# A change to a kernel

A Trainium2 kernel in raw Bass. Each change is traced through the code before it is run; then its result is given, and at the end why.

## The inputs

From the reference program:

~~~python
kernel_name = 'mk_xattn_ffn_d1_seqx_r4_30f332'
~~~

The reference program's inputs, by name, type and shape:

~~~text
x: float32 [8, 100, 256]
ctx_1024: float32 [8, 361, 256]
L0_xattn_Wq: float32 [256, 256]
L0_xattn_bq: float32 [256]
L0_xattn_Wk: float32 [256, 256]
L0_xattn_bk: float32 [256]
L0_xattn_Wv: float32 [256, 256]
L0_xattn_bv: float32 [256]
L0_xattn_Wo: float32 [256, 256]
L0_xattn_bo: float32 [256]
L0_ffn_router_w: float32 [256, 8]
L0_ffn_expert_bias: float32 [8]
L0_ffn_w1: float32 [8, 256, 256]
L0_ffn_w2: float32 [8, 256, 256]
L0_ffn_w3: float32 [8, 256, 256]
L0_ffn_sw1: float32 [256, 256]
L0_ffn_sw2: float32 [256, 256]
L0_ffn_sw3: float32 [256, 256]
~~~

## The kernel

This version passes the check below. Parts that the changes do not touch are left out, as marked.

~~~python
from contextlib import ExitStack
from typing import Any, NamedTuple
import numpy as np
import concourse.bass as bass
from concourse import mybir
F32 = mybir.dt.float32
F32R = mybir.dt.float32r
BF16 = mybir.dt.bfloat16
I32 = mybir.dt.int32
U32 = mybir.dt.uint32
ACT = mybir.ActivationFunctionType
ALU = mybir.AluOpType
AX_X = mybir.AxisListType.X
P = 128
BANK = 512
EPS = 1e-5
PARTS = 3
RUNS = [(0, 3, 0), (1, 3, 48), (2, 1, 99)]
PASSES = [(0, 0), (1, 0), (0, 1)]
FIRST = 16512
class Step(NamedTuple):
    pair: Any
    odd: int
    @property
    def n(self):
        return 2 * self.pair + self.odd
    def plus(self, k):
        return Step(self.pair + (self.odd + k) // 2, (self.odd + k) % 2)
def at(n):
    return Step(n // 2, n % 2)
def row(ap, n):
    return ap[bass.ds(n, 1)].rearrange("a r c -> (a r) c")
def row_of(ap, n):
    return ap[bass.ds(n, 1)].rearrange("a c -> (a c)")
def wait_count(eng, sem, count):
    if isinstance(count, int) and count <= 0:
        return
    eng.wait_ge(sem, count)
def xattn_ffn(nc, x, ctx_in, wq, bq, wk, bk, wv, bv, wo, bo, router_w, expert_bias,
              w1, w2, w3, sw1, sw2, sw3, out):
    B, SQ, D = x.shape
    SK = ctx_in.shape[1]
    H = 16
    HD = D // H
    E, _, F = w1.shape
    KC = D // P
    FC = F // P
    TC = (SK + P - 1) // P
    SKP = TC * P
    LAST = SK - (TC - 1) * P
    SKE = SK + SK % 2
    HG = 4
    G = H // HG
    GQ = HG * SQ
    COPIES = sum(k for _, k, _ in RUNS)
    ROWS = COPIES * HD + PARTS
    ONES = 96
    NT = B * SQ
    HALF = NT // 2
    HB = B // 2
    HM = H // KC
    SCALE = HD ** -0.5
    S_BANKS = TC
    TOPK = 2
    BLOCKS = (TOPK * NT + E * (P - 1)) // P
    VK = 8
    VB = E * VK
    UP = KC * 2 * F
    EW = 2 * UP + KC * 2 * D
    IDTOP = 4095
    FAR = 64
    XG, XB, YB = 8, 3, 4
    with ExitStack() as ctx:
        def place(offset, name, shape, dt=F32):
            return nc.alloc_sbuf_tensor_at(name, shape, dt, offset=offset)
        SIZE = {F32: 4, F32R: 4, I32: 4, U32: 4, BF16: 2}
        top = [FIRST]
        def take(size):
            top[0] += (size + 31) // 32 * 32
            return top[0] - (size + 31) // 32 * 32
        def sb(name, shape, dt=F32):
            size = SIZE[dt]
            for n in shape[1:]:
                size *= n
            return place(take(size), name, shape, dt)
        def sem(name):
            return ctx.enter_context(nc.semaphore(name))
        ONE = 4 * EW
# ... lines 89 to 106 left out
        select = place(middle + 2 * H * HALF, "select", [P, PARTS, HM, ROWS + 1], BF16)
        kp_ahead = place(middle + 2 * H * HALF + 2 * PARTS * HM * (ROWS + 1), "kp_ahead", [P, KC, PARTS, SKE], BF16)
        cx = [place(middle + 2 * ONE + i * 4 * TC * D, f"cx{i}", [P, TC, D]) for i in range(2)]
        kf = place(middle + 2 * ONE + 8 * TC * D, "kf", [P, KC, SKE])
# ... lines 111 to 131 left out
        kr = place(kr_at, "kr", [P, KC, SKE])
        kp = place(kr_at + 2912, "kp", [P, KC, PARTS, SKE], BF16)
        place_onehot = place(kr_at, "place_onehot", [SQ, B * TOPK, P], BF16)
        logitsT = place(kr_at + 4096, "logitsT", [E, NT])
# ... lines 136 to 185 left out
        slot_run = sb("slot_run", [SQ, B, TOPK], I32)
        slot_block = sb("slot_block", [SQ, B, TOPK])
        ids_i = sb("ids_i", [SQ, B, TOPK], I32)
        id_bits = sb("id_bits", [SQ, B, TOPK, 2], I32)
        id_part = sb("id_part", [SQ, B, TOPK, 2])
        count_i = sb("count_i", [P, P], I32)
        count_f = sb("count_f", [P, P])
        earlier = sb("earlier", [SQ, SQ], BF16)
        ones = sb("ones", [SQ, P], BF16)
        start_i = sb("start_i", [P, E, VK], I32)
        starts = sb("starts", [P, E, VK])
        before_v = sb("before_v", [P, VB])
        used = sb("used", [P, VB])
        used_before = sb("used_before", [P, VB])
        block_at = sb("block_at", [P, 1])
        block_id = sb("block_id", [P, BLOCKS])
        id_scale = sb("id_scale", [P, 1])
        part_i = sb("part_i", [P, 1], I32)
        run_i = sb("run_i", [P, 1], I32)
        run_of = sb("run_of", [P, 1])
        same_v = sb("same_v", [P, VB])
        expert_i = sb("expert_i", [P, 1], I32)
        expert_of = sb("expert_of", [P, 1])
        table = sb("table", [P, BLOCKS])
        idsT = sb("idsT", [P, P])
        row_out = sb("row_out", [P, BLOCKS], I32)
        row_in = sb("row_in", [P, BLOCKS], I32)
        block_expert = sb("block_expert", [1, BLOCKS], I32)
        table_seen = sb("table_seen", [1, 2])
        q_dram = nc.dram_tensor("q_parts", [PARTS, D, NT], BF16, kind="Internal").ap()
        xn_dram = nc.dram_tensor("xn_rows", [NT, D], F32, kind="Internal").ap()
        y_dram = nc.dram_tensor("expert_rows", [NT * TOPK, D], F32, kind="Internal").ap()
        k_dram = [nc.dram_tensor(f"k_parts{i}", [KC, PARTS, HD, HM, SKE], BF16, kind="Internal").ap() for i in range(3)]
        bank = [ctx.enter_context(nc.psum_tensor(f"bank{i}", [P, BANK], F32)) for i in range(8)]
        s_bank = bank[0:3]
        o_bank = bank[3]
        m_bank = bank[4:6]
        MID = range(5, 13)
        max_banks = [4 + h % 2 for h in range(MID.start)]
        max_banks += [(5, 7, 4)[(h - MID.start) % 3] for h in MID]
        max_banks += [4 + (h - MID.stop) % 2 for h in range(MID.stop, H)]
        first_max_banks = [2 + h % 2 for h in range(H)]
        second_max_banks = [4 + h % 2 for h in range(H)]
        first_mt_bank, *mt_bank = [b[ONES:ONES + PARTS, 0:HM * SQ // 2].bitcast(BF16) for b in (bank[1], bank[7], bank[0])]
        g_bank = bank[6:8]
        x2_bank = [(bank[4][:, 0:HALF], bank[5][:, 0:HALF]),
                   (bank[4][:, 0:2 * SQ], bank[4][:, 2 * SQ:4 * SQ]),
                   (bank[4][:, 0:SQ], bank[4][:, SQ:2 * SQ]),
                   (bank[6][:, 0:SQ], bank[6][:, SQ:2 * SQ])]
        logits_bank = [bank[6][0:E, 0:HALF], bank[5][0:E, 0:2 * SQ], bank[7][0:E, 0:2 * SQ]]
        lg_bank = bank[7][0:SQ, 256:256 + HB * E]
        rank_bank = bank[7][0:SQ, 320:320 + HB * E]
        count_bank = bank[3][:, 0:E]
        ids_bank = bank[6][:, 0:P]
        rows_bank = bank[7][:, 448:448 + BLOCKS]
        expert_bank = bank[7][0:1, 480:480 + BLOCKS]
        u_bank = bank[0:2]
        y_bank = bank[2:4]
        ht_bank = bank[4:6]
        xt_bank = bank[6:8]
        s_ones = sem("ident_base")
        s_ident = sem("ident_ready")
        s_const = sem("consts_ready")
        s_kones = sem("k_stack_ones")
        s_bk_mm = sem("k_bias_reordered")
        s_bk = sem("k_bias_ready")
        s_reorder = sem("reordering_ready")
        s_noshift = sem("shift_rows_zeroed")
        s_qcut = sem("query_cut_chain")
        s_step = sem("shift_chain")
        s_nrm = sem("norm_chain")
        s_apart = sem("wait_apart")
        s_iota = sem("iota_ready")
        d_x = [sem(f"x_in{i}") for i in range(3)]
        d_wkv = [sem("wk_in"), sem("wv_in")]
        d_wq = sem("wq_in")
        d_bias = sem("bias_in")
        d_late = sem("late_consts_in")
        s_wkv_hi = sem("wkv_hi_ready")
        s_wkv_lo = sem("wkv_lo_ready")
        s_vec = sem("vector_chain")
        s_gp = sem("pool_chain")
        s_var = sem("var_ready")
        s_rstd = sem("rstd_ready")
        s_xn = sem("xn_ready")
        s_xt_mm = sem("xn_transposed")
        s_xt = sem("xnT_ready")
        s_q_mm = sem("q_projected")
        s_qf = sem("qf_ready")
        s_qp = sem("q_parts_ready")
        d_q = [sem(f"q_parts_stored{i}") for i in range(2)]
        s_noshift_first = sem("first_shift_rows_zeroed")
        s_sel_zero = sem("select_zeroed")
        s_select = sem("select_ready")
        s_sel_mm = sem("first_stack_selected")
        s_sel_ev = sem("first_stack_evacuated")
        d_qst = [sem(f"q_stack_in{i}") for i in range(2)]
        d_cx = [sem(f"ctx_in{i}") for i in range(2)]
        s_ct_mm = sem("ctx_transposed")
        s_ct_hi = sem("ctxT_hi_ready")
        s_ct_lo = sem("ctxT_lo_ready")
        s_k_mm = sem("k_projected")
        s_k_ev = sem("k_evacuated")
        s_v_mm = sem("v_projected")
        s_v_ev = sem("v_evacuated")
        s_kp = sem("k_parts_ready")
        d_k = [sem(f"k_parts_stored_m{m}") for m in range(KC)]
        d_kst = [[sem(f"k_stack{i}_in_m{m}") for m in range(KC)] for i in range(2)]
        s_bv = sem("bv_spread")
        s_bias_mm = sem("bv_times_wo_done")
        s_bias = sem("output_bias_ready")
        s_m_mm = sem("max_scores_done")
        s_m_rd = sem("max_reduced")
        s_mp = sem("shift_parts_ready")
        s_mt_mm = sem("shift_transposed")
        s_mt_ev = sem("shift_evacuated")
        s_s_mm = sem("scores_done")
        s_exp = sem("exp_done")
        s_pv = sem("pv_done")
        s_sums = sem("sums_evacuated")
        s_sums_mm = sem("sums_transposed")
        s_norm = sem("heads_normalised")
        s_ht_mm = sem("heads_transposed")
        s_ht = sem("headsT_ready")
        s_o_mm = sem("attn_out_done")
        s_o_ev = sem("attn_out_added")
        s_xn2 = sem("xn2_ready")
        s_x2_mm = sem("xn2_transposed")
        s_x2_hi = sem("xn2T_hi_ready")
        s_x2_lo = sem("xn2T_lo_ready")
        s_rw_hi = sem("router_w_hi_ready")
        s_rw_lo = sem("router_w_lo_ready")
        s_lt_mm = sem("logitsT_done")
        s_lt = sem("logitsT_ready")
        s_lg_mm = sem("logits_done")
        s_lg = sem("logits_shifted")
        s_ex = sem("router_exp_done")
        s_chosen = sem("experts_chosen")
        s_csum = sem("chosen_summed")
        s_rank_mm = sem("ranks_done")
        s_count_mm = sem("counts_done")
        s_onehot = sem("onehots_ready")
        s_ids_mm = sem("ids_done")
        s_ids = sem("ids_evacuated")
        s_table = sem("table_ready")
        s_rows_mm = sem("rows_done")
        s_rows = sem("rows_ready")
        s_expert = sem("block_experts_ready")
        s_rconst = sem("router_consts_ready")
        d_xn = sem("xn_rows_stored")
        d_w = [sem(f"w_in{i}") for i in range(E + 1)]
        s_w_hi = sem("w_hi_ready")
        s_w_hi_act = sem("w_hi_ready_by_act")
        s_w = sem("w_ready")
        d_g = [sem(f"rows_in{i}") for i in range(XG)]
        s_tx = sem("rows_transposed")
        s_xhi = sem("rowsT_hi_ready")
        s_xlo = sem("rowsT_lo_ready")
        s_up = sem("up_done")
        s_sil = sem("silu_done")
        s_h = sem("hidden_ready")
        s_th = sem("hidden_transposed")
        s_hhi = sem("hT_hi_ready")
        s_hlo = sem("hT_lo_ready")
        s_dn = sem("down_done")
        s_yc = sem("down_lo_evacuated")
        s_y = sem("y_ready")
        d_s = [sem(f"rows_out{i}") for i in range(YB)]
        d_yb = [sem(f"expert_rows_in{b}") for b in range(B)]
        s_first = sem("first_expert_added")
        s_acc = sem("y_added")
        d_out = sem("out_stored")
        LATE = 5
        def chunk_order(g):
            return [1, 2, 0] if g % G == 0 else [0, 1, 2]
        QUERIES = [range(1), range(1, HB), range(HB, B)]
        LN2 = [range(0, 2), range(2, HB), range(HB, B - 2), range(B - 2, B - 1), range(B - 1, B)]
        X2 = [range(HB), range(HB, B - 2), range(B - 2, B - 1), range(B - 1, B)]
        ROUTE = [range(HB), range(HB, B)]
        FRONT = 4
        units = [(0, b) for b in range(FRONT)] + [(1, r) for r in range(BLOCKS)] + [(0, b) for b in range(FRONT, B)]
        UNITS = len(units)
        LN2_HI_OF = [1, 1, 1, 1, 2, 2, 3, 4]
        EXP0 = S_BANKS
        PV0 = 2
        O0 = 2
        xnT_banks = (0, 2, 6)
        q_banks = (2, 0, 6)
        block = ctx.enter_context(nc.Block())
        def half_batches(half):
            return range(half * HB, half * HB + HB)
        def query_cols(g):
            return slice(QUERIES[g][0] * SQ, (QUERIES[g][-1] + 1) * SQ)
        def tokens(part, c, first, last):
            half = first // HALF
            return xT_part[half][part][:, c, first - half * HALF:last - half * HALF]
        def queries(b, first, last, heads):
            cols = slice(b.n % HB * SQ, (b.n % HB + 1) * SQ)
            return qst[b.n // HB][first:last, heads, cols]
        def kp_of(b):
            return kp_ahead if b.n == 1 else kp
        def kp_free(b):
            return 16 * (b.n - (b.n in (1, 2)))
        def shift_bank(b, m):
            return first_mt_bank if b.n == 0 and m == 0 else mt_bank[m]
        def wkv_columns(t, i, by):
            t = t[:, i, :, :].rearrange("p c n -> p (c n)")
            if i:
                return t
            order = "p (m h d) -> p m d h" if by == "h" else "p (m d h) -> p m d h"
            return t.rearrange(order, h=HM, d=HD)
        def weight_parts(e):
            w, raw = (ws, ws_raw) if e == E else (wb, wb_raw)
            i = 0 if e == E else e
            down = [t[:, i, 2 * UP:EW].rearrange("p (c k n) -> p c k n", c=FC, k=2) for t in (w, raw)]
            return ((w[:, i, 0:UP], w[:, i, UP:2 * UP], raw[:, i, UP:2 * UP]),
                    (down[0][:, :, 0, :], down[0][:, :, 1, :], down[1][:, :, 1, :]))
        @block.sync
        def _(sp):
            def load_ctx(b):
                wait_count(sp, s_ct_mm, KC * (b.n - 1))
                sp.dma_start(cx[b.odd][:, 0:TC - 1, :], row(ctx_in, b.n)[0:(TC - 1) * P, :].rearrange(
                    "(c p) d -> p c d", p=P)).then_inc(d_cx[b.odd], 16)
                sp.dma_start(cx[b.odd][0:LAST, TC - 1, :], row(ctx_in, b.n)[(TC - 1) * P:SK, :]).then_inc(d_cx[b.odd], 16)
            def store_k(b, m):
                sp.wait_ge(s_kp, KC * b.n + m + 1)
                sp.dma_start(k_dram[b.n % 3][m].rearrange("k d h t -> (d h) k t"), kp_of(b)[:, m, :, :]).then_inc(d_k[m], 16)
            def stack_k(b, m):
                sp.wait_ge(d_k[m], 16 * (b.n + 1))
                sp.sem_inc(s_apart, 1)
                if b.n >= 2:
                    sp.wait_ge(s_s_mm, TC * (G * (b.n - 2) + G // KC * (m + 1)))
                    sp.sem_inc(s_apart, 1)
                for _, parts, first in RUNS:
                    sp.dma_start(kst[b.odd][first:first + parts * HD, m * HM:(m + 1) * HM, :],
                                 k_dram[b.n % 3][m][0:parts].rearrange("k d h t -> (k d) h t")
                                 ).then_inc(d_kst[b.odd][m], 16)
            def store_q(half, m):
                cols = query_cols(half + 1)
                sp.wait_ge(s_qp, KC * (half + 1) + m + 1)
                sp.dma_start(q_dram[:, m * P:(m + 1) * P, cols].rearrange("q p t -> p q t"),
                             qp[:, :, m, cols]).then_inc(d_q[half], 16)
            def stack_q_parts(half):
                built = 0 if half else SQ
                cols = slice(half * HALF + built, (half + 1) * HALF)
                sp.wait_ge(d_q[half], 16 * KC)
                for part, copies, first in RUNS:
                    for k in range(copies):
                        sp.dma_start(qst[half][first + k * HD:first + (k + 1) * HD, :, built:HALF],
                                     q_dram[part, :, cols].rearrange("(h d) t -> d h t", d=HD)).then_inc(d_qst[half], 16)
            def load_weights(e):
                if e < 3:
                    sp.wait_ge(s_wkv_lo, 2)
                    sp.wait_ge(s_bias, 1)
                    sp.wait_ge(d_q[1], 16 * KC)
                elif e < 5:
                    sp.wait_ge(s_s_mm, TC * G * HB)
                elif e == 5:
                    sp.wait_ge(s_ct_mm, KC * B)
                    sp.wait_ge(s_kp, KC * B)
                elif e < E:
                    sp.wait_ge(s_s_mm, TC * G * (B - E + e + 1))
                raw, i = (ws_raw, 0) if e == E else (wb_raw, e)
                up_raw = raw[:, i, UP:2 * UP].rearrange("p (c w n) -> p c w n", c=KC, w=2)
                down_raw = raw[:, i, 2 * UP:EW].rearrange("p (c k n) -> p c k n", c=FC, k=2)
                first, second, third = (sw1, sw3, sw2) if e == E else (w1[e], w3[e], w2[e])
                for dst, w in ((up_raw[:, :, 0, :], first), (up_raw[:, :, 1, :], second), (down_raw[:, :, 1, :], third)):
                    sp.dma_start(dst, w.rearrange("(c p) n -> p c n", p=P)).then_inc(d_w[e], 16)
            def load_x(g):
                batches = slice(QUERIES[g][0], QUERIES[g][-1] + 1)
                for first, last in ((0, 96), (96, SQ)):
                    sp.dma_start(x_all[first:last, batches, :], x[batches, first:last, :].rearrange("b q d -> q b d")
                                 ).then_inc(d_x[g], 16)
            def store_rows(batches):
                first, last = batches[0], batches[-1] + 1
                sp.wait_ge(s_xn2, last)
                sp.dma_start(xn_dram[first * SQ:last * SQ, :].rearrange("(b q) d -> q b d", q=SQ),
                             xn[:, first:last, :]).then_inc(d_xn, 16)
            sp.dma_start(x_all[:, 0, :], x[0]).then_inc(d_x[0], 16)
            sp.dma_start(wkv_sb[:, 0, :, :], wk.rearrange("(c p) n -> p c n", p=P)).then_inc(d_wkv[0], 16)
            sp.wait_ge(s_const, 2)
            load_ctx(at(0))
            sp.dma_start(wq_sb[:, :, :], wq.rearrange("(c p) n -> p c n", p=P)).then_inc(d_wq, 16)
            sp.dma_start(bq_col[:, :], bq.rearrange("(c p) -> p c", p=P), allow_slow_non_contiguous=True).then_inc(d_bias, 16)
            sp.dma_start(bk_col[:, :], bk.rearrange("(c p) -> p c", p=P), allow_slow_non_contiguous=True).then_inc(d_bias, 16)
            load_ctx(at(1))
            load_x(1)
            sp.dma_start(wkv_sb[:, 1, :, :], wv.rearrange("(c p) n -> p c n", p=P)).then_inc(d_wkv[1], 16)
            load_ctx(at(2))
            load_x(2)
            sp.dma_start(wo_sb[:, :, :], wo.rearrange("(c p) n -> p c n", p=P)).then_inc(d_late, 16)
            sp.dma_start(bv_col[:, :], bv.rearrange("(c p) -> p c", p=P), allow_slow_non_contiguous=True).then_inc(d_late, 16)
            sp.dma_start(bo_rows[:, :], bo.partition_broadcast(SQ)).then_inc(d_late, 16)
            sp.dma_start(rw_sb[:, :, :], router_w.rearrange("(c p) e -> p c e", p=P)).then_inc(d_late, 16)
            sp.dma_start(eb_row[:, :], expert_bias.partition_broadcast(SQ)).then_inc(d_late, 16)
            load_ctx(at(3))
            sp.wait_ge(s_kones, 2)
            store_k(at(0), 0)
            stack_k(at(0), 0)
            store_k(at(0), 1)
            stack_k(at(0), 1)
            store_k(at(1), 0)
            store_q(0, 0)
            store_q(0, 1)
            store_k(at(1), 1)
            stack_q_parts(0)
            stack_k(at(1), 0)
            stack_k(at(1), 1)
            store_k(at(2), 0)
            store_k(at(2), 1)
            def iteration(i, weights):
                if i.n + 4 < B:
                    load_ctx(i.plus(4))
                if i.n == 1:
                    for m in range(KC):
                        store_q(1, m)
                stack_k(i.plus(2), 0)
                if i.n == 0:
                    stack_k(i.plus(2), 1)
                if i.n + 3 < B:
                    for m in range(KC):
                        store_k(i.plus(3), m)
                if i.n:
                    stack_k(i.plus(2), 1)
                if weights is not None:
                    load_weights(weights)
                if i.n == 1:
                    stack_q_parts(1)
            for n, e in enumerate((E, None, 0, 1, 2, 3)):
                iteration(at(n), e)
            load_weights(4)
            load_weights(5)
            store_rows(LN2[0])
            store_rows(LN2[1])
            load_weights(6)
            store_rows(LN2[2])
            store_rows(LN2[3])
            load_weights(7)
            store_rows(LN2[4])
            for i in range(YB):
                sp.wait_ge(d_s[i], 16 * (BLOCKS // YB))
            for b in range(B):
                sp.dma_start(yb[:, b, :, :], y_dram[b * SQ * TOPK:(b + 1) * SQ * TOPK, :].rearrange(
                    "(q k) d -> q k d", k=TOPK)).then_inc(d_yb[b], 16)
            for b in range(B):
                sp.wait_ge(s_acc, b + 1)
                sp.dma_start(out[b], x_all[:, b, :]).then_inc(d_out, 16)
            sp.wait_ge(d_out, 16 * B)
        @block.gpsimd
        def _(gp):
            gp.memset(ident[:, :], 0.0).then_inc(s_ones, 1)
            gp.memset(identb[:, :], 0.0).then_inc(s_ones, 1)
            gp.wait_ge(s_ones, 2)
            for t in (ident, identb):
                gp.affine_select(out=t[:, :], in_=t[:, :], compare_op=ALU.not_equal, fill=1.0, base=0,
                                 pattern=[[-1, P]], channel_multiplier=1).then_inc(s_ident, 1)
            gp.memset(half_neg[:, :], -0.5).then_inc(s_gp, 1)
            pair_of_ones = float(np.array([0x3F803F80], np.uint32).view(np.float32)[0])
            gp.wait_ge(s_gp, 1)
            def ones_rows(i):
                gp.memset(kst[i][ONES:ROWS, :, :].rearrange("r h t -> r (h t)").bitcast(F32), pair_of_ones).then_inc(s_kones, 1)
            def rstd_of(round_, batches):
                cols = slice(batches[0], batches[-1] + 1)
                gp.wait_ge(s_var, round_)
                gp.tensor_tensor(rstd[:, cols], var_eps[:, cols], half_neg[0:SQ, cols], ALU.pow).then_inc(s_rstd, 1)
            def cut_query(g, m):
                cols = query_cols(g)
                gp.wait_ge(s_qf, KC * g + m + 1)
                gp.tensor_tensor(qr[:, m, cols], qf[:, m, cols], qp[:, 0, m, cols], ALU.subtract).then_inc(s_qcut, 1)
                gp.wait_ge(s_qcut, 2 * m + 1)
                gp.tensor_copy(qp[:, 1, m, cols], qr[:, m, cols]).then_inc(s_qcut, 1)
                gp.wait_ge(s_qcut, 2 * m + 2)
                gp.tensor_tensor(qp[:, 2, m, cols], qr[:, m, cols], qp[:, 1, m, cols], ALU.subtract).then_inc(s_qp, 1)
            def numbers():
                gp.iota(count_i[:, :], pattern=[[1, P]], base=0, channel_multiplier=0).then_inc(s_iota, 1)
                gp.iota(start_i[:, :, :], pattern=[[0, E], [P, VK]], base=0, channel_multiplier=0).then_inc(s_iota, 1)
                gp.iota(part_i[:, :], pattern=[[0, 1]], base=0, channel_multiplier=1).then_inc(s_iota, 1)
                gp.iota(ids_i[:, :, :], pattern=[[-SQ * TOPK, B], [-1, TOPK]], base=IDTOP, channel_multiplier=-TOPK
                        ).then_inc(s_iota, 1)
                gp.wait_ge(s_rconst, 1)
                gp.affine_select(out=earlier[:, :], in_=earlier[:, :], compare_op=ALU.is_gt, fill=0.0, base=0,
                                 pattern=[[1, SQ]], channel_multiplier=-1).then_inc(s_iota, 1)
            gp.wait_ge(s_gp, 1)
            ones_rows(0)
            gp.wait_ge(s_kones, 1)
            rstd_of(1, QUERIES[0])
            gp.wait_ge(s_rstd, 1)
            gp.wait_ge(s_xn, 1)
            ones_rows(1)
            gp.wait_ge(s_kones, 2)
            def split_part(b, m):
                parts = kp_of(b)
                n = 2 * (KC * b.n + m) + 1
                gp.wait_ge(s_k_ev, KC * b.n + m + 1)
                gp.tensor_tensor(kr[:, m, :], kf[:, m, :], parts[:, m, 0, :], ALU.subtract).then_inc(s_gp, 1)
                gp.wait_ge(s_gp, n + 1)
                wait_count(gp, d_k[m], kp_free(b))
                gp.sem_inc(s_apart, 1)
                gp.tensor_copy(parts[:, m, 1, :], kr[:, m, :]).then_inc(s_gp, 1)
                gp.wait_ge(s_gp, n + 2)
                gp.tensor_tensor(parts[:, m, 2, :], kr[:, m, :], parts[:, m, 1, :], ALU.subtract).then_inc(s_kp, 1)
            def split_k(b):
                for m in range(KC):
                    split_part(b, m)
            cuts = [0]
            def cut_piece(e, n):
                upper, lower, raw = weight_parts(e)[n]
                cuts[0] += 1
                gp.tensor_copy(upper, raw).then_inc(s_w_hi, 1)
                gp.wait_ge(s_w_hi, cuts[0])
                ins = gp.tensor_tensor(lower, raw, upper.bitcast(F32), ALU.subtract)
                if n:
                    ins.then_inc(s_w, 1)
            def cut_weights(e, shifts=0):
                gp.wait_ge(d_w[e], 48)
                for n in range(2):
                    wait_count(gp, s_mp, shifts + n if shifts else 0)
                    cut_piece(e, n)
            split_part(at(0), 0)
            rstd_of(2, QUERIES[1])
            gp.wait_ge(s_rstd, 2)
            split_part(at(0), 1)
            split_k(at(1))
            split_k(at(2))
            rstd_of(3, QUERIES[2])
            gp.wait_ge(s_rstd, 3)
# ... lines 612 to 642 left out
            def gather(r):
                wait_count(gp, s_tx, r - XG + 1)
                gp.indirect_dma_start(out=xg[r % XG][:, :], out_offset=None, in_=xn_dram,
                                      in_offset=bass.IndirectOffsetOnAxis(ap=row_in[:, r:r + 1].bitcast(U32), axis=0),
                                      bounds_check=NT - 1, oob_is_err=False).then_inc(d_g[r % XG], 16)
            def scatter(r):
                gp.wait_ge(s_y, FRONT + r + 1)
                gp.indirect_dma_start(out=y_dram,
                                      out_offset=bass.IndirectOffsetOnAxis(ap=row_out[:, r:r + 1].bitcast(U32), axis=0),
                                      in_=yr[r % YB][:, :], in_offset=None,
                                      bounds_check=NT * TOPK - 1, oob_is_err=False).then_inc(d_s[r % YB], 16)
# ... lines 654 to 662 left out
        def _(act):
            act.sem_inc(s_exp, EXP0)
            def ctx_hi(b):
                wait_count(act, s_v_mm, 2 * (b.n - 1) if b.n > 1 else 0)
                for c in range(KC):
                    act.wait_ge(s_ct_mm, KC * b.n + c + 1)
                    act.activation(ct_part[b.odd][0][:, c, :], m_bank[c][:, 0:SKP], ACT.Copy).then_inc(s_ct_hi, 1)
            def xn_transposed(g):
                for c in range(KC):
                    act.wait_ge(s_xt_mm, KC * g + c + 1)
                    act.activation(xnT[:, c, query_cols(g)], bank[xnT_banks[g] + c][:, 0:len(QUERIES[g]) * SQ],
                                   ACT.Copy).then_inc(s_xt, 1)
            def query(g, m):
                src = bank[q_banks[g] + m][:, 0:len(QUERIES[g]) * SQ]
                act.wait_ge(s_q_mm, KC * g + m + 1)
                act.activation(qf[:, m, query_cols(g)], src, ACT.Identity, bias=bq_col[:, m:m + 1])
                act.activation(qp[:, 0, m, query_cols(g)], src, ACT.Identity, bias=bq_col[:, m:m + 1]).then_inc(s_qf, 1)
            def evacuate_k(b, m):
                wait_count(act, s_kp, KC * (b.n - 1) + m + 1)
                wait_count(act, d_k[m], kp_free(b))
                act.wait_ge(s_k_mm, KC * b.n + m + 1)
                act.activation(kf[:, m, :], g_bank[m][:, 0:SKE], ACT.Identity, bias=bk_order[:, m:m + 1])
                act.activation(kp_of(b)[:, m, 0, :], g_bank[m][:, 0:SKE], ACT.Identity,
                               bias=bk_order[:, m:m + 1]).then_inc(s_k_ev, 1)
# ... lines 687 to 696 left out
            def evacuate_shift(b, m):
                act.wait_ge(s_mt_mm, KC * b.n + m + 1)
                act.activation(queries(b, ONES, ONES + PARTS, slice(m * HM, (m + 1) * HM)),
                               shift_bank(b, m).rearrange("s (h q) -> s h q", h=HM), ACT.Copy).then_inc(s_mt_ev, 1)
            def exponentials(b, g, evacuate_next=False):
                act.wait_ge(s_pv, G * b.n + g - 1 + PV0)
                for n, c in enumerate(chunk_order(g)):
                    act.wait_ge(s_s_mm, TC * (G * b.n + g) + n + 1)
                    rows = P if c < TC - 1 else LAST
                    act.activation(probs[g % 2][0:rows, c, :], s_bank[c][0:rows, 0:GQ], ACT.Exp, scale=SCALE).then_inc(s_exp, 1)
                    if n == 1 and evacuate_next:
                        evacuate_shift(b.plus(1), 0)
            def evacuate_sums(b):
                act.wait_ge(s_pv, G * (b.n + 1) + PV0)
                act.activation(sums[:, :], o_bank[:, 0:G * SQ], ACT.Copy).then_inc(s_sums, 1)
            def evacuate_heads(b):
                act.wait_ge(s_ht_mm, b.n + 1)
                act.activation(headsT[:, :, :], g_bank[0][:, 0:KC * SQ].rearrange("p (c q) -> p c q", c=KC),
                               ACT.Copy).then_inc(s_ht, 1)
            def weights_hi(e):
                act.wait_ge(d_w[e], 48)
                for upper, _, raw in weight_parts(e):
                    ins = act.activation(upper, raw, ACT.Copy)
                ins.then_inc(s_w_hi_act, 1)
            def xn2_hi(n):
                cols = (X2[n][0] * SQ, (X2[n][-1] + 1) * SQ)
                act.wait_ge(s_x2_mm, n + 1)
                for c in range(KC):
                    ins = act.activation(tokens(0, c, *cols), x2_bank[n][c], ACT.Copy)
                ins.then_inc(s_x2_hi, 1)
            def logits_transposed(n):
                cols = (slice(0, HALF), slice(HALF, (B - 2) * SQ), slice((B - 2) * SQ, NT))[n]
                act.wait_ge(s_lt_mm, n + 1)
                act.activation(logitsT[:, cols], logits_bank[n], ACT.Copy).then_inc(s_lt, 1)
            def router_exp(n):
                batches = slice(ROUTE[n][0], ROUTE[n][-1] + 1)
                act.wait_ge(s_lg, n + 1)
                act.activation(ex[:, batches, :], logits[:, batches, :], ACT.Exp).then_inc(s_ex, 1)
            def silu(u):
                rows = P if units[u][0] else SQ
                act.wait_ge(s_up, u + 1)
                wait_count(act, s_h, u - 1)
                act.activation(sil[u % 2][0:rows, :], u_bank[u % 2][0:rows, 0:F], ACT.Silu).then_inc(s_sil, 1)
            def hidden_hi(u):
                rows = P if units[u][0] else SQ
                act.wait_ge(s_th, u + 1)
                wait_count(act, s_dn, u - 1)
                act.activation(hTb[u % 2][0][:, :, 0:rows],
                               ht_bank[u % 2][:, 0:FC * P].rearrange("p (c t) -> p c t", c=FC)[:, :, 0:rows],
                               ACT.Copy).then_inc(s_hhi, 1)
            def rows_hi(r):
                act.wait_ge(s_tx, r + 1)
                wait_count(act, s_up, FRONT + r - XB + 1)
                act.activation(xTb[r % XB][0][:, :, :], xt_bank[r % 2][:, 0:KC * P].rearrange("p (c t) -> p c t", c=KC),
                               ACT.Copy).then_inc(s_xhi, 1)
            def down_lo(u):
                if units[u][0]:
                    act.wait_ge(s_dn, u + 1)
                    wait_count(act, s_y, u - 1)
                    act.activation(yc[u % 2][:, :], y_bank[u % 2][:, D:2 * D], ACT.Copy).then_inc(s_yc, 1)
            def first_stack(n):
                act.wait_ge(s_sel_mm, n + 1)
                act.activation(qst[0][0:ROWS, n * HG:(n + 1) * HG, 0:SQ],
                               bank[n][0:ROWS, 0:GQ].rearrange("s (h q) -> s h q", h=HG),
                               ACT.Copy).then_inc(s_sel_ev, 1)
            def wkv_hi(i):
                act.wait_ge(d_wkv[i], 16)
                act.activation(wkv_columns(wkv_part[0], i, "d"), wkv_columns(wkv_sb, i, "h"), ACT.Copy).then_inc(s_wkv_hi, 1)
# ... lines 765 to 873 left out
        def _(pe):
            def ctx_transposes(b):
                pe.wait_ge(d_cx[b.odd], 32 * (b.pair + 1))
                wait_count(pe, s_m_rd, H * (b.n - 2))
                for c in range(KC):
                    for t in range(TC):
                        mm = pe.transpose(m_bank[c][:, t * P:(t + 1) * P], cx[b.odd][:, t, c * P:(c + 1) * P], ident[:, :])
                    mm.then_inc(s_ct_mm, 1)
# ... lines 882 to 917 left out
            def max_scores(b, h, banks=max_banks):
                if banks[h] in banks[:h]:
                    last = max(k for k in range(h) if banks[k] == banks[h])
                    pe.wait_ge(s_m_rd, H * b.n + last + 1)
                pe.matmul(bank[banks[h]][0:SQ, 0:SK], queries(b, 0, ROWS, h), kst[b.odd][0:ROWS, h, 0:SK],
                          start=True, stop=True).then_inc(s_m_mm, 1)
            def shift_transpose(b, m):
                pe.wait_ge(s_mp, KC * b.n + m + 1)
                if m == 0 and b.n > 1:
                    pe.wait_ge(s_m_rd, H * b.n + MID.stop)
                for h in range(HM):
                    mm = pe.transpose(shift_bank(b, m)[:, h * SQ:(h + 1) * SQ], mp[m][:, :, h], identb[0:SQ, 0:SQ])
                mm.then_inc(s_mt_mm, 1)
            def scores(b, g, n):
                c = chunk_order(g)[n]
                first, last = c * P, min((c + 1) * P, SK)
                pe.wait_ge(s_exp, TC * (G * b.n + g - 1) + chunk_order(g - 1).index(c) + 1 + EXP0)
                for j in range(HG):
                    h = HG * g + j
                    mm = pe.matmul(s_bank[c][0:last - first, j * SQ:(j + 1) * SQ], kst[b.odd][0:ROWS, h, first:last],
                                   queries(b, 0, ROWS, h), start=True, stop=True)
                mm.then_inc(s_s_mm, 1)
            def context(b, g):
                for n, c in enumerate(chunk_order(g)):
                    pe.wait_ge(s_exp, TC * (G * b.n + g) + n + 1 + EXP0)
                    rows = P if c < TC - 1 else LAST
                    for j in range(HG):
                        mm = pe.matmul(o_bank[32 * j:32 * j + 32, g * SQ:(g + 1) * SQ],
                                       vaug[b.odd][0:rows, c, HG * g + j, :], probs[g % 2][0:rows, c, j * SQ:(j + 1) * SQ],
                                       start=(n == 0), stop=(n == TC - 1))
                mm.then_inc(s_pv, 1)
            def transpose_sums(b):
                pe.wait_ge(s_sums, b.n + 1)
                for g in range(G):
                    mm = pe.transpose(o_bank[0:SQ, g * P:(g + 1) * P], sums[:, g * SQ:(g + 1) * SQ], ident[:, :])
                mm.then_inc(s_sums_mm, 1)
            def transpose_heads(b, bank_free):
                pe.wait_ge(s_norm, b.n + 1)
                pe.wait_ge(*bank_free)
                rows = heads_q[:, :, :].rearrange("q h d -> q (h d)")
                for c in range(KC):
                    mm = pe.transpose(g_bank[0][:, c * SQ:(c + 1) * SQ], rows[:, c * P:(c + 1) * P], ident[0:SQ, 0:SQ])
                mm.then_inc(s_ht_mm, 1)
            def attn_out(b):
                pe.wait_ge(s_ht, b.n + 1)
                for c in range(KC):
                    mm = pe.matmul(g_bank[0][0:SQ, 0:D], headsT[:, c, :], wo_sb[:, c, :], start=(c == 0), stop=(c == KC - 1))
                mm.then_inc(s_o_mm, 1)
            pe.sem_inc(s_pv, PV0)
            pe.wait_ge(s_ident, 2)
            def xn_transposes(g):
                pe.wait_ge(s_xn, QUERIES[g][-1] + 1)
                for c in range(KC):
                    for j, b in enumerate(QUERIES[g]):
                        mm = pe.transpose(bank[xnT_banks[g] + c][:, j * SQ:(j + 1) * SQ], xn[:, b, c * P:(c + 1) * P],
                                          ident[0:SQ, 0:SQ])
                    mm.then_inc(s_xt_mm, 1)
            def query(g, m):
                if m == 0:
                    pe.wait_ge(d_wq, 16)
                    pe.wait_ge(s_xt, KC * (g + 1))
                for c in range(KC):
                    mm = pe.matmul(bank[q_banks[g] + m][:, 0:len(QUERIES[g]) * SQ], wq_sb[:, c, m * P:(m + 1) * P],
                                   xnT[:, c, query_cols(g)], start=(c == 0), stop=(c == KC - 1))
                mm.then_inc(s_q_mm, 1)
            def select_heads(n):
                m = n // 2
                pe.wait_ge(s_qp, m + 1)
                for j in range(HG):
                    for part in range(PARTS):
                        mm = pe.matmul(bank[n][0:ROWS, j * SQ:(j + 1) * SQ], select[:, part, n * HG % HM + j, 0:ROWS],
                                       qp[:, part, m, 0:SQ], start=(part == 0), stop=(part == PARTS - 1))
                mm.then_inc(s_sel_mm, 1)
# ... lines 991 to 1032 left out
            def bias_product():
                pe.wait_ge(s_bv, 1)
                pe.wait_ge(s_qf, 3 * KC)
                for c in range(KC):
                    mm = pe.matmul(g_bank[1][0:SQ, D:2 * D], bv_wide[:, c, :], wo_sb[:, c, :], start=(c == 0), stop=(c == KC - 1))
                mm.then_inc(s_bias_mm, 1)
# ... lines 1039 to 1062 left out
            def logits_transposes(n):
                pe.wait_ge(s_lt, (1, 3)[n])
                for j, b in enumerate(ROUTE[n]):
                    mm = pe.transpose(lg_bank[:, j * E:(j + 1) * E], logitsT[:, b * SQ:(b + 1) * SQ], ident[0:E, 0:E])
                mm.then_inc(s_lg_mm, 1)
# ... lines 1068 to 1222 left out
            def ids(n):
                pe.wait_ge(s_onehot, n + 1)
                first, last = ROUTE[n][0] * TOPK, (ROUTE[n][-1] + 1) * TOPK
                for j in range(first, last):
                    mm = pe.matmul(ids_bank, block_onehot[:, j, :, :].rearrange("q k v -> q (k v)"), place_onehot[:, j, :],
                                   start=(j == 0), stop=(j == B * TOPK - 1))
                if n == 1:
                    mm.then_inc(s_ids_mm, 1)
            def block_rows():
                pe.wait_ge(s_table, 1)
                pe.matmul(expert_bank, expert_of[:, :], table[:, :], start=True, stop=True)
                pe.wait_ge(s_ids, 1)
                pe.matmul(rows_bank, idsT[:, :], table[:, :], start=True, stop=True).then_inc(s_rows_mm, 1)
            def rows_transposes(r):
                pe.wait_ge(d_g[r % XG], 16 * (r // XG + 1))
                if r == 1:
                    pe.wait_ge(s_expert, 1)
                wait_count(pe, s_xlo, r - 1)
                for c in range(KC):
                    mm = pe.transpose(xt_bank[r % 2][:, c * P:(c + 1) * P], xg[r % XG][:, c * P:(c + 1) * P], ident[:, :])
                mm.then_inc(s_tx, 1)
# ... lines 1244 to 1261 left out
            def hidden_transposes(u):
                rows = P if units[u][0] else SQ
                pe.wait_ge(s_h, u + 1)
                wait_count(pe, s_hlo, u - 1)
                for c in range(FC):
                    mm = pe.transpose(ht_bank[u % 2][:, c * P:c * P + rows], hid[u % 2][0:rows, c * P:(c + 1) * P],
                                      ident[0:rows, 0:rows])
                mm.then_inc(s_th, 1)
# ... lines 1270 to 1325 left out
        def _(ve):
            chain = [0]
            def link(ins):
                chain[0] += 1
                ins.then_inc(s_vec, 1)
                ve.wait_ge(s_vec, chain[0])
            ve.sem_inc(s_o_ev, O0)
            for i in range(2):
                ve.memset(cx[i][:, TC - 1, :], 0.0).then_inc(s_const, 1)
# ... lines 1335 to 1340 left out
            def row_stats(b):
                r = x_all[:, bass.ds(b, 1), :].rearrange("q a d -> q (a d)")
                return ve.bn_stats(stats[:, bass.ds(b, 1), :].rearrange("q a s -> q (a s)"), r)
            def var_and_eps(batches):
                first, last = batches[0], batches[-1]
                for b in batches:
                    ins = row_stats(b)
                link(ins)
                for b in batches:
                    ins = ve.bn_aggr(mv[:, b, :], stats[:, b, :])
                link(ins)
                ve.tensor_scalar(var_eps[:, first:last + 1], mv[:, first:last + 1, 1], EPS, None, ALU.add).then_inc(s_var, 1)
            def normalise_x(ready, round_, batches):
                ve.wait_ge(s_rstd, round_)
                for b in batches:
                    ve.tensor_scalar(xn[:, b, :], x_all[:, b, :], mv[:, b, 0:1], rstd[:, b:b + 1],
                                     ALU.subtract, ALU.mult).then_inc(ready, 1)
            def cut_query(g, m):
                cols = query_cols(g)
                ve.wait_ge(s_qf, KC * g + m + 1)
                link(ve.tensor_tensor(qr[:, m, cols], qf[:, m, cols], qp[:, 0, m, cols], ALU.subtract))
                link(ve.tensor_copy(qp[:, 1, m, cols], qr[:, m, cols]))
                ve.tensor_tensor(qp[:, 2, m, cols], qr[:, m, cols], qp[:, 1, m, cols], ALU.subtract).then_inc(s_qp, 1)
            def ctx_lo(b):
                for c in range(KC):
                    ve.wait_ge(s_ct_hi, KC * b.n + c + 1)
                    ve.tensor_tensor(ct_part[b.odd][1][:, c, :], m_bank[c][:, 0:SKP],
                                     ct_part[b.odd][0][:, c, :].bitcast(F32), ALU.subtract).then_inc(s_ct_lo, 1)
            def reduce_max(b, h, banks=max_banks):
                ve.wait_ge(s_m_mm, H * b.n + h + 1)
                ve.tensor_reduce(negm[:, h:h + 1, 0], bank[banks[h]][0:SQ, 0:SK], AX_X, ALU.max,
                                 negate=True).then_inc(s_m_rd, 1)
# ... lines 1373 to 1400 left out
            def router_runs():
                link(ve.tensor_scalar(run_i[:, :], part_i[:, :], VB - 1, None, ALU.bitwise_and))
                link(ve.tensor_copy(run_of[:, :], run_i[:, :]))
                ve.tensor_scalar(same_v[:, :], count_f[:, 0:VB], run_of[:, 0:1], float(-FAR), ALU.is_equal, ALU.mult)
                link(ve.tensor_scalar(before_v[:, :], count_f[:, 0:VB], run_of[:, 0:1], None, ALU.is_lt))
                ve.tensor_tensor(before_v[:, :], before_v[:, :], same_v[:, :], ALU.add)
                ve.tensor_copy(id_part[:, :, :, :], id_bits[:, :, :, :])
                link(ve.tensor_scalar(expert_of[0:VB, :], expert_i[0:VB, :], 1.0 / FAR, None, ALU.mult))
            def maxima_and_shifts(b, before=False, banks=max_banks, first=0):
                for h in range(first, H):
# ... lines 1411 to 1415 left out
                    if h == HM and b.n == 1:
                        ve.wait_ge(s_bias_mm, 1)
                        link(ve.tensor_tensor(out_bias[:, :], g_bank[1][0:SQ, D:2 * D], bo_rows[:, :], ALU.add))
                        ve.sem_inc(s_bias, 1)
                    if h == 5 and before:
                        add_bias(b.plus(-2))
# ... lines 1422 to 1434 left out
            def normalise(b):
                ve.wait_ge(s_sums_mm, b.n + 1)
                both = o_bank[0:SQ, 0:2 * D].rearrange("q (h w) -> q h w", h=H)
                ve.reciprocal(rden[:, :], both[:, :, 0]).then_inc(s_nrm, 1)
                ve.wait_ge(s_nrm, b.n + 1)
                ve.tensor_tensor(heads_q[:, :, :], both[:, :, HD:2 * HD],
                                 rden[:, :].unsqueeze(2).to_broadcast([SQ, H, HD]), ALU.mult).then_inc(s_norm, 1)
            def add_bias(b):
                link(ve.tensor_tensor(x_all[:, b.n, :], x_all[:, b.n, :], out_bias[:, :], ALU.add))
            def add_attn_out(b):
                ve.wait_ge(s_o_mm, b.n + 1)
                row = x_all[:, bass.ds(b.n, 1), :].rearrange("q a d -> q (a d)")
                ve.tensor_tensor(row, g_bank[0][0:SQ, 0:D], row, ALU.add).then_inc(s_o_ev, 1)
            def weights_lo(i):
                ve.wait_ge(s_wkv_hi, i + 1)
                ve.tensor_tensor(wkv_columns(wkv_part[1], i, "d"), wkv_columns(wkv_sb, i, "h"),
                                 wkv_columns(wkv_part[0].bitcast(F32), i, "d"), ALU.subtract).then_inc(s_wkv_lo, 1)
            def values_pad(i):
                ve.memset(vaug[i][:, :, :, :], 1.0).then_inc(s_const, 1)
# ... lines 1454 to 1476 left out
            def iteration(i, project=True, maxima=True, before=True):
                if project:
                    ctx_lo(i.plus(3))
                if maxima:
                    maxima_and_shifts(i.plus(1), before)
                elif before:
                    normalise(i.plus(-1))
            def xn2_lo(n):
                cols = (X2[n][0] * SQ, (X2[n][-1] + 1) * SQ)
                ve.wait_ge(s_x2_hi, n + 1)
                for c in range(KC):
                    ins = ve.tensor_tensor(tokens(1, c, *cols), x2_bank[n][c], tokens(0, c, *cols).bitcast(F32),
                                           ALU.subtract)
                ins.then_inc(s_x2_lo, 1)
# ... lines 1491 to 1507 left out
            def span(n):
                return slice(ROUTE[n][0], ROUTE[n][-1] + 1)
            def wide(t, n):
                return t[:, span(n)].unsqueeze(2).to_broadcast([SQ, len(ROUTE[n]), E])
            def shift_logits(n):
                ve.wait_ge(s_lg_mm, n + 1)
                lg = lg_bank.rearrange("q (b e) -> q b e", e=E)
                link(ve.tensor_reduce(rowmax[:, span(n)], lg, AX_X, ALU.max))
                ve.tensor_tensor(logits[:, span(n), :], lg, wide(rowmax, n), ALU.subtract).then_inc(s_lg, 1)
            def scores_of(n):
                many = len(ROUTE[n])
                ve.wait_ge(s_ex, n + 1)
                link(ve.tensor_reduce(esum[:, span(n)], ex[:, span(n), :], AX_X, ALU.add))
                link(ve.reciprocal(erec[:, span(n)], esum[:, span(n)]))
                link(ve.tensor_tensor(score[:, span(n), :], ex[:, span(n), :], wide(erec, n), ALU.mult))
                link(ve.tensor_tensor(biased[:, span(n), :], score[:, span(n), :],
                                      eb_row[:, :].unsqueeze(1).to_broadcast([SQ, many, E]), ALU.add))
            def top_of(n):
                for b in ROUTE[n]:
                    ins = ve.max(top8[:, b, :], biased[:, b, :])
                link(ins)
                for b in ROUTE[n]:
                    ins = ve.max_index(top8_i[:, b, :], top8[:, b, :], biased[:, b, :])
                link(ins)
            def choose(n):
                for b in ROUTE[n]:
                    ins = ve.tensor_tensor(is12[:, b, :, :], count_f[0:SQ, 0:E].unsqueeze(1).to_broadcast([SQ, TOPK, E]),
                                           top8_i[:, b, 0:TOPK].unsqueeze(2).to_broadcast([SQ, TOPK, E]), ALU.is_equal)
                link(ins)
                ve.tensor_tensor(chosen[:, span(n), :], is12[:, span(n), 0, :], is12[:, span(n), 1, :],
                                 ALU.add).then_inc(s_chosen, 1)
# ... lines 1539 to 1551 left out
            def onehots(n):
                first, last = ROUTE[n][0] * TOPK, (ROUTE[n][-1] + 1) * TOPK
                many = last - first
                if n == 0:
                    for m in range(KC):
                        ve.wait_ge(d_k[m], 16 * B)
                    ve.wait_ge(s_pv, G * (B - 1) + PV0)
                def pairs(t):
                    return t[:, :, :].rearrange("q b k -> q (b k)")[:, first:last]
                ve.tensor_tensor(place_onehot[:, first:last, :], count_f[0:SQ, :].unsqueeze(1).to_broadcast([SQ, many, P]),
                                 pairs(slot_place).unsqueeze(2).to_broadcast([SQ, many, P]), ALU.is_equal)
                link(ve.tensor_tensor(block_hit[:, 0:many, :], count_f[0:SQ, 0:VB].unsqueeze(1).to_broadcast([SQ, many, VB]),
                                      pairs(slot_block).unsqueeze(2).to_broadcast([SQ, many, VB]), ALU.is_equal))
            def block_onehots(n):
                first, last = ROUTE[n][0] * TOPK, (ROUTE[n][-1] + 1) * TOPK
                many = last - first
                for k in range(2):
                    ins = ve.tensor_tensor(block_onehot[:, first:last, k, :], block_hit[:, 0:many, :],
                                           id_part[:, :, :, :].rearrange("q b j k -> q (b j) k")[:, first:last, k:k + 1]
                                           .to_broadcast([SQ, many, VB]), ALU.mult)
                ins.then_inc(s_onehot, 1)
            def gates_of(n):
                for k in range(TOPK):
                    ins = ve.tensor_tensor(picked[:, span(n), k, :], is12[:, span(n), k, :], score[:, span(n), :], ALU.mult)
                link(ins)
                ve.tensor_reduce(gate12[:, span(n), :], picked[:, span(n), :, :], AX_X, ALU.add)
            def block_table():
                ve.wait_ge(s_count_mm, 1)
                link(ve.tensor_tensor(used[:, :].rearrange("p (e k) -> p e k", k=VK),
                                      count_bank.unsqueeze(2).to_broadcast([P, E, VK]), starts[:, :, :], ALU.is_gt))
                link(ve.tensor_tensor(used_before[:, :], used[:, :], before_v[:, :], ALU.mult))
                link(ve.tensor_reduce(block_at[:, :], used_before[:, :], AX_X, ALU.add))
                ve.tensor_scalar(table[:, :], block_id[:, :], block_at[:, 0:1], id_scale[:, 0:1], ALU.is_equal,
                                 ALU.mult).then_inc(s_table, 1)
            def block_rows():
                ve.wait_ge(s_rows_mm, 1)
                ve.tensor_scalar(row_out[:, :], rows_bank, -1.0, float(IDTOP), ALU.mult, ALU.add).then_inc(s_rows, 1)
                ve.wait_ge(s_rows, 1)
                link(ve.tensor_scalar(row_in[:, :], row_out[:, :], 1, None, ALU.logical_shift_right))
                ve.tensor_scalar(row_in[:, :], row_in[:, :], NT - 1, None, ALU.min).then_inc(s_rows, 1)
                ve.tensor_copy(block_expert[:, :], expert_bank).then_inc(s_expert, 1)
            def hidden(u):
                rows = P if units[u][0] else SQ
                ve.wait_ge(s_sil, u + 1)
                wait_count(ve, s_th, u - 1)
                ve.tensor_tensor(hid[u % 2][0:rows, :], u_bank[u % 2][0:rows, F:2 * F], sil[u % 2][0:rows, :],
                                 ALU.mult).then_inc(s_h, 1)
            def hidden_lo(u):
                rows = P if units[u][0] else SQ
                ve.wait_ge(s_hhi, u + 1)
                ve.tensor_tensor(hTb[u % 2][1][:, :, 0:rows],
                                 ht_bank[u % 2][:, 0:FC * P].rearrange("p (c t) -> p c t", c=FC)[:, :, 0:rows],
                                 hTb[u % 2][0][:, :, 0:rows].bitcast(F32), ALU.subtract).then_inc(s_hlo, 1)
            def rows_lo(r):
                ve.wait_ge(s_xhi, r + 1)
                ve.tensor_tensor(xTb[r % XB][1][:, :, :], xt_bank[r % 2][:, 0:KC * P].rearrange("p (c t) -> p c t", c=KC),
                                 xTb[r % XB][0][:, :, :].bitcast(F32), ALU.subtract).then_inc(s_xlo, 1)
# ... lines 1609 to 1618 left out
            def weights_lo_of(e):
                ve.wait_ge(s_w_hi_act, e - 5)
                for upper, lower, raw in weight_parts(e):
                    ins = ve.tensor_tensor(lower, raw, upper.bitcast(F32), ALU.subtract)
                ins.then_inc(s_w, 1)
# ... lines 1624 to 1690 left out
_INS = ['x', 'ctx_1024', 'L0_xattn_Wq', 'L0_xattn_bq', 'L0_xattn_Wk', 'L0_xattn_bk', 'L0_xattn_Wv', 'L0_xattn_bv',
        'L0_xattn_Wo', 'L0_xattn_bo', 'L0_ffn_router_w', 'L0_ffn_expert_bias', 'L0_ffn_w1', 'L0_ffn_w2', 'L0_ffn_w3',
        'L0_ffn_sw1', 'L0_ffn_sw2', 'L0_ffn_sw3']
def kernel(**inputs):
# ... lines 1695 to 1700 left out
    for name in _INS:
        a = _np.ascontiguousarray(inputs[name])
        arrays[f"in_{name}_dram"] = a
        args.append(nc.dram_tensor(f"in_{name}_dram", a.shape, _mybir.dt.from_np(a.dtype), kind="ExternalInput").ap())
    shape = _np.shape(inputs['x'])
    args.append(nc.dram_tensor("out_0_dram", shape, _mybir.dt.float32, kind="ExternalOutput").ap())
    xattn_ffn(nc, *args)
    r = _run(nc, [arrays], core_ids=[0])
    return r.results[0]["out_0_dram"]
~~~

## The check

Each version is built for the chip and then run in the instruction-level simulator with its race detector on. The run must end, and the outputs must be finite and agree with the reference within bounds. A version can fail by a data race, a semaphore race, a deadlock, NaN or inf, wrong values, a read of memory that it has not written, or a refusal by the build. The simulator fills memory that was never written with NaN and refuses most reads of bytes that still belong to an earlier tile.

## Change 1, to the kernel above

~~~diff
--- before.py
+++ after.py
@@ -383,9 +383,9 @@
             cols = slice(b.n % HB * SQ, (b.n % HB + 1) * SQ)
             return qst[b.n // HB][first:last, heads, cols]
         def kp_of(b):
-            return kp_ahead if b.n == 1 else kp
+            return kp_ahead if b.n in (1, 3) else kp
         def kp_free(b):
-            return 16 * (b.n - (b.n in (1, 2)))
+            return 16 * (b.n - (1 if 1 <= b.n <= 4 else 0))
         def shift_bank(b, m):
             return first_mt_bank if b.n == 0 and m == 0 else mt_bank[m]
         def wkv_columns(t, i, by):
~~~

### Trace

1. Inventory.
 - Hunk line 1, `kp_of`: batch 3 now uses `kp_ahead` as well as batch 1. This touches ACT `evacuate_k`, Pool `split_part` and SP `store_k`.
 - Hunk line 2, `kp_free`: the counts waited on `d_k[m]` change. The old values for b=0..7 were 0, 0, 16, 48, 64, 80, 96, 112. The new values are 0, 0, 16, 32, 48, 80, 96, 112.

2. Are all users of the buffer consistent? `evacuate_k` writes `kp_of(b)[:, m, 0, :]`, `split_part` uses `parts = kp_of(b)`, and `store_k` reads `kp_of(b)[:, m, :, :]`. All three go through the function, and shapes and dtypes of the two buffers match. There is no stale name.

3. Are the reuse counts right, taken as counts?
 - b=2 in `kp` follows batch 0 and needs 16.
 - b=3 in `kp_ahead` follows batch 1 and needs stores 0 and 1, so 32.
 - b=4 in `kp` follows batch 2 and needs 48.
 - b=5 in `kp` follows batch 4 and needs 80.
 
 The arithmetic agrees with the new table.

4. Is `kp_ahead` still free memory at batch 3? It sits after `select`, below `cx` at `middle + 2 * ONE`. `select` is not extended. Expert weights 3 and 4 wait for `s_s_mm` at `TC * G * HB`, meaning the scores of batches 0..3. Those scores read `kst`, filled by `stack_k(at(3), m)`, which follows the batch 3 store. Weights 0..2 are loaded earlier, but the placements of `wb` and `middle` are in lines left out, so nothing is claimed about them.

5. Do the lower thresholds name completed stores? The Trainium skill warns that two DMAs in flight on one semaphore can meet a wait for the first before its data has landed. So each pair of successive stores on `d_k[m]` must be separated.
 - Stores 0 and 1: `stack_k(at(0), m)` waits for 16 before `store_k(at(1), m)`.
 - Stores 1 and 2: `stack_k(at(1), 0)` and `stack_k(at(1), 1)` wait for 32 before `store_k(at(2), ...)`.
 - Stores 2 and 3: in `iteration` with i=0, `stack_k(2,0)` and, by `if i.n == 0`, `stack_k(2,1)` both wait for 48 before `store_k(3, m)`.
 
 Thus the waits of 16, 32 and 48 each name finished stores.

6. Stores 3 and 4, SP iteration i=1. The order is `stack_k(3, 0)` (waits `d_k[0]` >= 64), `store_k(4, 0)`, `store_k(4, 1)`, and then `if i.n: stack_k(3, 1)`, which waits `d_k[1]` >= 64. For m=0 the wait of 64 precedes store 4. For m=1 store 4 is issued before SP has waited for store 3 on `d_k[1]`.

7. What else orders store (3,1) before store (4,1)? `store_k(4,1)` waits `s_kp` >= 2*4+1+1 = 10. That increment comes from `split_part(4,1)`, behind `evacuate_k(4,1)`. Before the change both waited `d_k[1]` >= 64, so store 3 had landed before `s_kp` could reach 10. Now both wait for 48, which stores 0..2 already supply. The remaining waits of `evacuate_k(4,1)` are `s_kp` >= 8 and `s_k_mm` >= 10. The first says the parts of batch 3 were made, not that they were stored.

8. Could another path close it? `stack_k(3,0)` waits `s_s_mm` >= 3*(4+2) = 18, batch 1 scores, which read `kst` of batch 1, not of batch 3. Its `d_k[0]` >= 64 covers the other store. The `d_k[1]` waits of ACT and Pool before this point ask for at most 48, and `onehots` waits far later. Both stores come from the SP queue, but the skill says a shared queue gives no completion order between DMAs. Part of `project_k` is left out; no printed line there waits on this store.

9. Consequence. With 48 on `d_k[1]`, stores (3,1) and (4,1) may each be partly complete, and their increments together can reach 64. `stack_k(3,1)` then passes and reads `k_dram[0][1]` while store (3,1) may still be writing. The wait of 64 can be met by different sets of increments.

10. Later stores: b=5 waits 80 in ACT, and store 5 needs that, so stores 3 and 4 are both complete by then. Later batches wait 16*b and stay exact. The only open pair is 3 and 4 with m=1.

11. Weighing. Buffer reuse itself is guarded. The lost 64-wait for batch 4 was also what separated two stores on `d_k[1]`, and iteration 1 issues store 4 ahead of the wait for store 3. The forecast is a semaphore race on `d_k[1]`; the stale read of `k_dram` is the data side of that same fault and comes behind it. Timing may hide it in the values, since store 3 is issued long before, but no wait orders it.

Verdict before the run: it fails with a semaphore race (chance of passing: 12 in 100).

### Result

The version failed with a semaphore race.

~~~text
SemaphoreRace: SP (I-309) waits for semaphore $153 k_parts_stored_m1 >= 64, which can be met by SP (I-286) (incremented it to 64) and also by SP (I-307) (incremented it to 80): on hardware the wait may pass after either.
~~~

## Trying a fix

Trace steps 6, 7 and 9 found it: I-309 is `stack_k(at(3), 1)` waiting 64 on `k_parts_stored_m1`, I-286 is store (3,1), and I-307 is store (4,1), reaching 80. Store 4 must follow store 3's completion; `store_k` can supply that without restoring batch 4's buffer wait.

~~~diff
--- before.py
+++ after.py
@@ -409,4 +409,6 @@
                 sp.dma_start(cx[b.odd][0:LAST, TC - 1, :], row(ctx_in, b.n)[(TC - 1) * P:SK, :]).then_inc(d_cx[b.odd], 16)
             def store_k(b, m):
+                wait_count(sp, d_k[m], 16 * b.n)
+                sp.sem_inc(s_apart, 1)
                 sp.wait_ge(s_kp, KC * b.n + m + 1)
                 sp.dma_start(k_dram[b.n % 3][m].rearrange("k d h t -> (d h) k t"), kp_of(b)[:, m, :, :]).then_inc(d_k[m], 16)
~~~

Store (4,1) now starts only after SP has seen 64, so its increments follow all those that I-309 counts. The new waits name only stores SP issued earlier, none dependent on the waiting store, so they close no cycle. `kp_free` and the second buffer stay as changed. The remaining risk is a left-out placement overlapping `kp_ahead` during batch 3; the two expert weight loads that likely cover it wait for that batch's scores. Chance of passing: 83 in 100.

The patched version passed the check.

The check no longer reports a wait on `d_k[1]` that a later store's increments can meet; the run was in the simulator, not on a chip. The patch cures the fault. It gives up only the overlap of stores (3,1) and (4,1); its other waits repeat order already present. Batch 4's production still waits for 48. That two expert loads likely cover `kp_ahead` was a guess at left-out lines.

## Why change 1 failed

The deciding rule comes from the DMA page of the Trainium skill: DMAs through one queue are not ordered in completion, and with two in flight on one semaphore their increments can mix. Before the change, the ACT and Pool waits on `kp_free(at(4))` kept these two stores apart, although they were written to guard the buffer. A chip could thus pass the wait early and load stale `k_dram[0][1]` into `kst[1]` (not run).

The trace in hindsight. The forecast was right, and steps 6 and 7 decided it. Step 4 left the placement of `kp_ahead` against early weights to left-out lines; the patched version keeps batch 3 there and passes, which settles that doubt for the check. Step 8 is wrong to speak of printed lines of `project_k`: none of its lines is printed. The message settles that nothing in the left-out lines orders the pair. The runs showed no second fault.

To carry over. When a wait on a DMA semaphore is lowered, for a double buffer or for any other reason, check every other wait on that semaphore: each increment that such a wait does not count must be ordered after the wait, or after the increments that it counts. The old, stricter wait may have been what gave that order.
